# Transformer layer: windowed attention, dense feed-forward and top-two routed expert feed-forward

A Trainium2 kernel in raw Bass, and a series of changes to it. Each change is traced through the code, then its result is given.

The kernel first normalises the input in eight groups of 512 rows: rows are loaded into two halves of `xg`, stored to `xn_dram`, copied to `xn`, transposed into PSUM, copied to `xt` and multiplied by the gate weights into `bank[4]`. The vector engine then picks two experts per row, and the GpSimd engine scatters the rows into per-expert slots of `xs_dram`. Meanwhile a dense loop of eight turns runs windowed attention and a feed-forward network, in which most float32 operands are split into a high and a low part and multiplied in three passes. A later loop over 39 blocks runs the routed experts, and their rows are added to the dense result. Each engine has its own program, and counting semaphores such as `xt_copied`, `s_free`, `t_free`, `m_full` and `m_free` order the hand-overs of buffers and banks.

## The inputs

The reference program's inputs, by name, type and shape:

~~~text
L0_attn_x: float32 [1, 4096, 256]
L0_attn_Wq: float32 [256, 256]
L0_attn_bq: float32 [256]
L0_attn_Wk: float32 [256, 256]
L0_attn_bk: float32 [256]
L0_attn_Wv: float32 [256, 256]
L0_attn_bv: float32 [256]
L0_attn_Wo: float32 [256, 256]
L0_attn_bo: float32 [256]
L0_attn_gamma: float32 [256]
L0_attn_beta: float32 [256]
L0_attn_W1: float32 [256, 1024]
L0_attn_b1: float32 [1024]
L0_attn_W2: float32 [1024, 256]
L0_attn_b2: float32 [256]
L0_ffn_gate_w: float32 [8, 256]
L0_ffn_gate_b: float32 [8]
L0_ffn_up_w: float32 [8, 816, 256]
L0_ffn_up_b: float32 [8, 816]
L0_ffn_gp_w: float32 [8, 816, 256]
L0_ffn_gp_b: float32 [8, 816]
L0_ffn_down_w: float32 [8, 256, 816]
L0_ffn_down_b: float32 [8, 256]
~~~

## The kernel

This version passes the check below. Parts that the changes do not touch are left out, as marked.

~~~python
import concourse.bass as bass
from concourse import mybir
from contextlib import ExitStack
import numpy as np
F32, F32R = mybir.dt.float32, mybir.dt.float32r
I32, U32, BF16 = mybir.dt.int32, mybir.dt.uint32, mybir.dt.bfloat16
ALU, ACT, AX = mybir.AluOpType, mybir.ActivationFunctionType, mybir.AxisListType
ds = bass.ds
P = 128
S, D, H, DH, WIN = 4096, 256, 8, 32, 64
KC = D // P
F1 = 4 * D
FC1 = F1 // P
E, F = 8, 816
NT = S // P
GT = 4
GN = GT * P
NG = S // GN
WT = GT + 1
WN = WT * P
PADROWS = S + 2 * WIN
BT = 2 * P
NB = (2 * S - E) // BT + E
SLOTS = NB * BT
REC = D + 2
FCH = 7
FR = F - (FCH - 1) * P
GRW = WIN + FR
GUC = 2 * KC * P
GUW = (FCH - 1) * GUC + KC * GRW
DWW = FCH * D
BIW = 2 * FCH
EPS = 1e-5
SCALE = float(DH) ** -0.5
NEG = -1e30
C_ID, C_MID, C_LAST, C_FIRST, C_TRI, C_ONE = 0, 128, 384, 640, 896, 1024
C_REV, C_TOK, C_BLK, C_EPS, C_HOT = 1152, 1160, 1192, 1192 + NB, 1193 + NB
C_W = C_HOT + 1
# ... lines 39 to 54 left out
PROJ_X = ["XT0", "XT1", "XT2"]
PROJ = ["Q0", "Q1", "K0", "K1", "K2", "K3"] + [f"V{j}" for j in range(WT)]
TURN = (["O0", "O1", "OT0", "A0", "O2", "OT1", "A1", "O3", "OT2", "A2"] + PROJ_X + ["OT3", "A3"] + PROJ
        + ["X0", "X1"] + [f"F{c}" for c in range(FC1)] + ["Y0", "Y1"])
LEAD = PROJ_X + PROJ
LAST = [u for u in TURN if u not in LEAD]
HI = ("XT", "OT", "Q", "K", "X")
assert len(TURN) % 2 == 0 and len(LEAD) % 2 == 0
ROUTE_EXP, ROUTE_PICKS = 14, 15
def m_use(name, g, last=False):
    if g is None:
        n = LEAD.index(name)
        return n % 2, n // 2
    n = (LAST if last else TURN).index(name)
    return n % 2, g * (len(TURN) // 2) + (len(LEAD) + n) // 2
def hi_use(name, g, last=False):
    def before(uses):
        return sum(u.startswith(HI) for u in uses)
    if g is None:
        return before(LEAD[:LEAD.index(name)])
    uses = LAST if last else TURN
    return g * before(TURN) + before(LEAD) + before(uses[:uses.index(name)])
def program(nc, x, wq, wk, wv, wo, w1, w2, gate, rows, cols, gu_rec, dw_rec, bi_rec, const, out):
    xn_dram = nc.dram_tensor("xn_dram", (PADROWS, D), F32, kind="Internal").ap()
    xs_dram = nc.dram_tensor("xs_dram", (SLOTS, REC), F32, kind="Internal").ap()
    y_dram = nc.dram_tensor("y_dram", (2 * S, D), F32, kind="Internal").ap()
    with ExitStack() as ctx:
        def sems(names):
            return [ctx.enter_context(nc.semaphore(n)) for n in names.split()]
        def phase():
            stack = ExitStack()
            def tile(name, shape, dtype=F32):
                return stack.enter_context(nc.sbuf_tensor(name, [P, *shape] if isinstance(shape, list) else shape, dtype))
            return stack, tile
        bank = [ctx.enter_context(nc.psum_tensor(f"bank{i}", [P, 512], F32)) for i in range(8)]
# ... lines 90 to 198 left out
        DENSE = [(wq, wq_s, KC, D), (wk, wk_s, KC, D), (wv, wv_s, KC, D), (wo, wo_s, KC, D), (w1, w1_s, KC, F1), (w2, w2_s, FC1, D)]
        passed = dict(zip((mybir.EngineType.SP, mybir.EngineType.Pool, mybir.EngineType.DVE), sems("passed_sp passed_pool passed_dve")))
        def one(ap):
            return ap.rearrange("p o d -> p (o d)")
        def spread(ap, shape):
            return ap.rearrange("p (n o) -> p n o", o=1).to_broadcast(shape)
        def across(ap, shape):
            return ap.rearrange("p (o n) -> p o n", o=1).to_broadcast(shape)
        def wait_dense_done(eng):
            b, n = m_use("Y1", NG - 1, True)
            eng.wait_ge(m_free[b], n + 1)
            for k in range(2):
                eng.wait_ge(scattered[k], 16 * NT)
        def ring(c):
            return c % 3 if c < FCH - 1 else 3
        def before(b, c):
            n = FCH * b + (c - 2 if 3 <= c < FCH - 1 else c - 3 if c < 3 else 0)
            return None if isinstance(b, int) and n <= 0 else n
        def settle(eng):
            eng.sem_inc(passed[eng.engine])
        def through(b, p, n):
            return (b - p) * (n // 2) + n
        def blocks_of(eng, body):
            body(0, 0)
            body(1, 1)
            with eng.Fori(0, (NB - 3) // 2) as i:
                body(i * 2 + 2, 0)
                body(i * 2 + 3, 1)
            body(NB - 1, (NB - 1) % 2)
        block = ctx.enter_context(nc.Block())
        @block.sync
        def _(sp):
# ... lines 231 to 238 left out
            def store_xn(g, par):
                sp.wait_ge(xn_ready, g * GT + GT)
                settle(sp)
                sp.dma_start(xn_dram[ds(g * GN + WIN, GN), :].rearrange("(t p) d -> p t d", p=P), xg[:, par]).then_inc(xn_stored, 16)
            with sp.Fori(0, NG // 2 - 1) as i:
                for par in range(2):
                    g = i * 2 + par
                    store_xn(g, par)
                    sp.wait_ge(xn_stored, g * 16 + 16)
                    settle(sp)
                    sp.wait_ge(xn_kept, g + 1)
                    settle(sp)
                    sp.wait_ge(xt_full, g + 1)
                    settle(sp)
                    sp.dma_start(xg[:, par], x_g[ds(g + 2, 1)].rearrange("o p t d -> p (o t) d")).then_inc(xg_loaded[par], 16)
            for g in (NG - 2, NG - 1):
                store_xn(g, g % 2)
            sp.wait_ge(zrec_ready, 2)
            sp.dma_start(xn_dram[0:WIN, :], zrec[0:WIN, 0:D]).then_inc(pads_filled, 16)
            sp.dma_start(xn_dram[WIN + S:PADROWS, :], zrec[0:WIN, 0:D]).then_inc(pads_filled, 16)
            sp.dma_start(xs_dram.rearrange("(n p) c -> p n c", p=P), across(zrec[:, :], [P, SLOTS // P, REC])).then_inc(xs_filled, 16)
            sp.wait_ge(pads_filled, 32)
            sp.wait_ge(xn_stored, 16 * NG)
            sp.wait_ge(slots_ready, 1)
            sp.wait_ge(wraw_split, len(DENSE))
            def load_group(g):
                sp.dma_start(xwin[:, :, :], xn_dram[ds(g * GN, WN), :].rearrange("(t p) d -> p t d", p=P)).then_inc(win_loaded, 16)
            def load_residual(g):
                sp.dma_start(xres[:, :, :], x_g[ds(g, 1)].rearrange("o p t d -> p (o t) d")).then_inc(xres_loaded, 16)
            load_group(0)
            load_residual(0)
            b, n = m_use("XT2", None)
            sp.wait_ge(m_full[b], n + 1)
            settle(sp)
            load_group(1)
            with sp.Fori(0, NG - 2) as g:
                b, n = m_use("XT2", g)
                sp.wait_ge(m_full[b], n + 1)
                settle(sp)
                load_group(g + 2)
                b, n = m_use("Y1", g)
                sp.wait_ge(m_free[b], n + 1)
                settle(sp)
                load_residual(g + 1)
            b, n = m_use("Y1", NG - 2)
            sp.wait_ge(m_free[b], n + 1)
            settle(sp)
            load_residual(NG - 1)
            wait_dense_done(sp)
            sp.wait_ge(xs_filled, 16)
            def load_gu(b, p, wait=True):
                if wait:
                    sp.wait_ge(gu_split, (b - 1) * FCH)
                settle(sp)
                e = sp.value_load(blk_e[0:1, ds(b, 1)], min_val=0, max_val=E - 1)
                sp.dma_start(raw_gu[:, p], gu_rec[ds(e, 1)].rearrange("o p w -> p (o w)")).then_inc(gu_loaded[p], 16)
                if wait:
                    sp.wait_ge(ct_full, b - 1)
                    settle(sp)
                    sp.wait_ge(y_kept, (b - 1) * 2)
                    settle(sp)
                sp.dma_start(xr[:, p], xs_dram[ds(b * BT, BT), :].rearrange("(t p) c -> p t c", p=P)).then_inc(xr_loaded[p], 16)
            def load_dw(b, p, wait=True):
                if wait:
                    sp.wait_ge(dw_split, (b - 1) * FCH)
                settle(sp)
                e = sp.value_load(blk_e[0:1, ds(b, 1)], min_val=0, max_val=E - 1)
                sp.dma_start(raw_dw[:, p], dw_rec[ds(e, 1)].rearrange("o p w -> p (o w)")).then_inc(dw_loaded[p], 16)
            def load_bias(b, p, wait=True):
                if wait:
                    sp.wait_ge(z_ready, (b - 1) * FCH)
                settle(sp)
                e = sp.value_load(blk_e[0:1, ds(b, 1)], min_val=0, max_val=E - 1)
                sp.dma_start(bias[:, p], bi_rec[ds(e, 1)].rearrange("o p w -> p (o w)")).then_inc(bi_loaded[p], 16)
# ... lines 313 to 328 left out
            def load_rows(g, p):
                for k in range(2):
                    sp.dma_start(yg[:, p, k], y_dram[ds(g * GN + k * S, GN), :].rearrange("(t p) d -> p t d", p=P)).then_inc(yg_loaded[p], 16)
            def store_out(g):
                sp.wait_ge(sum_2, g + 1)
                settle(sp)
                sp.dma_start(out_g[ds(g, 1)].rearrange("o p t d -> p (o t) d"), xn[:, ds(g * GT, GT), :]).then_inc(out_stored, 16)
            load_rows(0, 0)
            load_rows(1, 1)
            with sp.Fori(0, NG // 2 - 1) as i:
                for p in range(2):
                    store_out(i * 2 + p)
                    load_rows(i * 2 + (p + 2), p)
            store_out(NG - 2)
            store_out(NG - 1)
            sp.wait_ge(out_stored, 16 * NG)
        @block.gpsimd
        def _(pool):
            def load_dense(n):
                src, _, chunks, width = DENSE[n]
                if n >= 2:
                    pool.wait_ge(wraw_split, n - 1)
                pool.dma_start(wraw[:, n % 2, 0:chunks * width].rearrange("p (c n) -> p c n", c=chunks),
                               src.rearrange("(c p) n -> p c n", p=P)).then_inc(wraw_loaded[n % 2], 16)
            load_dense(0)
            nc.gpsimd.memset(zrec[:, :], 0.0).then_inc(zrec_ready, 1)
            pool.wait_ge(zrec_ready, 1)
            nc.gpsimd.iota(zrec[:, D:D + 1].bitcast(I32), [[0, 1]], base=2 * S, channel_multiplier=1).then_inc(zrec_ready, 1)
            for n, (_, dst, chunks, width) in enumerate(DENSE):
                if n + 1 < len(DENSE):
                    load_dense(n + 1)
                pool.wait_ge(wraw_loaded[n % 2], 16 * (n // 2 + 1))
                w = wraw[:, n % 2, 0:chunks * width]
                hi, lo = (dst[:, part].rearrange("p c n -> p (c n)") for part in range(2))
                nc.gpsimd.tensor_copy(hi, w).then_inc(wraw_hi, 1)
                pool.wait_ge(wraw_hi, n + 1)
                nc.gpsimd.tensor_tensor(lo, w, hi.bitcast(F32), ALU.subtract).then_inc(wraw_split, 1)
            pool.wait_ge(xs_filled, 16)
            pool.wait_ge(slots_ready, 1)
            pool.wait_ge(xn_kept, NG)
            with pool.Fori(0, NT // 2) as i:
                for k in range(2):
                    pool.wait_ge(scattered[k], i * 32)
                settle(pool)
                for par in range(2):
                    t = i * 2 + par
                    for k in range(2):
                        index = sidx[:, 2 * par + k:2 * par + k + 1]
                        nc.gpsimd.tensor_copy(stage[:, par, k, 0:D], one(xn[:, ds(t, 1), :])).then_inc(staged, 1)
                        nc.gpsimd.tensor_copy(stage[:, par, k, D:REC], one(meta[:, k, ds(t, 1), :])).then_inc(staged, 1)
                        nc.gpsimd.tensor_copy(index, slot[:, k, ds(t, 1)]).then_inc(staged, 1)
                        pool.wait_ge(staged, t * 6 + (3 * k + 3))
                        settle(pool)
                        nc.gpsimd.indirect_dma_start(xs_dram, bass.IndirectOffsetOnAxis(index, 0), stage[:, par, k, :], None).then_inc(scattered[k], 16)
            def residual(g):
                pool.wait_ge(xres_loaded, g * 16 + 16)
                for j in range(GT):
                    pool.wait_ge(x2_ready, g * GT + (j + 1))
                    nc.gpsimd.tensor_tensor(xres[:, j, :], xres[:, j, :], x2[:, j, :], ALU.add).then_inc(x2_half, 1)
                    pool.wait_ge(x2_half, g * GT + (j + 1))
                    nc.gpsimd.tensor_tensor(xres[:, j, :], xres[:, j, :], b2_b, ALU.add).then_inc(x2_summed, 1)
            pool.wait_ge(small_loaded, 16 * 8)
            with pool.Fori(0, NG) as g:
                residual(g)
            wait_dense_done(pool)
            for p in range(2):
                nc.gpsimd.memset(ht[:, p, 1, FCH - 1, :].bitcast(F32), 0.0).then_inc(pad_low, 1)
            pool.wait_ge(pad_low, 2)
            def keep_meta(b, p):
                pool.wait_ge(xr_loaded[p], through(b, p, 16))
                if not isinstance(b, int) or b >= 2:
                    pool.wait_ge(y_sent[p], (b - p) * 16)
                    pool.wait_ge(y_ready, b - 1)
                settle(pool)
                nc.gpsimd.tensor_copy(dest[:, 2 * p:2 * p + 2], xr[:, p, :, D].bitcast(U32)).then_inc(y_kept, 1)
                nc.gpsimd.tensor_copy(wgt[:, p, :], xr[:, p, :, D + 1]).then_inc(y_kept, 1)
            def dw_low(b, p, c):
                cs = slice(c * D, (c + 1) * D)
                pool.wait_ge(dw_hi, b * FCH + (c + 1))
                nc.gpsimd.tensor_tensor(dw_s[:, 1, cs], raw_dw[:, p, cs], dw_s[:, 0, cs].bitcast(F32), ALU.subtract).then_inc(dw_split, 1)
            def h_low(b, p, c):
                m = P if c < FCH - 1 else FR
                pool.wait_ge(hhi_ready, b * FCH + (c + 1))
                nc.gpsimd.tensor_tensor(ht[0:m, p, 1, c, :], hf[0:m, ring(c), :], ht[0:m, p, 0, c, :].bitcast(F32), ALU.subtract).then_inc(h_split, 1)
            def send(b, p):
                pool.wait_ge(y_ready, b + 1)
                settle(pool)
                for t in range(2):
                    index = dest[:, 2 * p + t:2 * p + t + 1]
                    nc.gpsimd.indirect_dma_start(y_dram, bass.IndirectOffsetOnAxis(index, 0), ys[:, p, t, :], None,
                                                 bounds_check=2 * S - 1, oob_is_err=False).then_inc(y_sent[p], 16)
            def body(b, p):
                keep_meta(b, p)
                for c in range(FCH):
                    if not isinstance(b, int) or b >= 1:
                        dw_low(b - 1, 1 - p, c)
                    h_low(b, p, c)
                if not isinstance(b, int) or b >= 1:
                    send(b - 1, 1 - p)
            blocks_of(pool, body)
            for c in range(FCH):
                dw_low(NB - 1, (NB - 1) % 2, c)
            send(NB - 1, (NB - 1) % 2)
        @block.scalar
        def _(act):
            def sqrt_group(g, par):
                act.wait_ge(stats_ready, g * GT + GT)
                nc.scalar.activation(sd[:, par], mv[:, par, :, 1], ACT.Sqrt, bias=eps).then_inc(sd_ready, 1)
            def copy_group(g, par, pair):
                act.wait_ge(xn_ready, g * GT + GT)
                nc.scalar.activation(xn[:, ds(g * GT, GT), :], xg[:, par], ACT.Copy).then_inc(xn_kept, 1)
                act.wait_ge(xt_full, g + 1)
                act.wait_ge(gate_full, pair * 2)
                for k in range(KC):
                    nc.scalar.activation(xt[:, par, k, :], bank[2 * par + k][:, :], ACT.Copy).then_inc(xt_copied, 1)
            act.wait_ge(const_loaded, 16)
            with act.Fori(0, NG // 2) as i:
                for par in range(2):
                    sqrt_group(i * 2 + par, par)
                    copy_group(i * 2 + par, par, i)
            act.wait_ge(route, ROUTE_EXP)
            nc.scalar.activation(rt[8][:, :, :], rt[7][:, :, :], ACT.Exp).then_inc(route_exp, 1)
            nc.scalar.activation(r1[6][:, :], r1[5][:, :], ACT.Exp).then_inc(route_exp, 1)
            def full(name, g, last=False):
                b, n = m_use(name, g, last)
                act.wait_ge(m_full[b], n + 1)
                return m_bank[b]
            def window_hi(g):
                for n in range(3):
                    w = BT if n < 2 else P
                    bk = full(f"XT{n}", g)
                    nc.scalar.activation(xw_h[:, :, n * BT:n * BT + w], bk[:, :].rearrange("p (k c) -> p k c", k=KC)[:, :, 0:w], ACT.Copy).then_inc(m_hi, 1)
            def q_hi(g):
                for c in range(KC):
                    bk = full(f"Q{c}", g)
                    nc.scalar.activation(q_h[:, c, :], bk[:, :], ACT.Identity, bias=col[:, c:c + 1]).then_inc(m_hi, 1)
            def k_hi(g):
                for n in range(4):
                    c, half = n // 2, n % 2
                    bk = full(f"K{n}", g)
                    nc.scalar.activation(k_h[:, c, half * WN // 2:(half + 1) * WN // 2], bk[:, 0:WN // 2], ACT.Identity, bias=col[:, 2 + c:3 + c]).then_inc(m_hi, 1)
            def probs(g, j):
                act.wait_ge(neg_max, g * GT + (j + 1))
                for r in range(4):
                    for c in range(KC):
                        h = r + 4 * c
                        nc.scalar.activation(sm[:, j % 2, h, :], sm[:, j % 2, h, :], ACT.Exp, bias=nmx[:, j % 2, h:h + 1], scale=SCALE,
                                             accum_out=sums[:, j % 2, h:h + 1]).then_inc(probs_ready, 1)
            def pt_copy(g, j):
                for u in (1, 3):
                    act.wait_ge(t_full[1], (g * GT + j) * 2 + (u // 2 + 1))
                    nc.scalar.activation(pt[:, 1].rearrange("p a n -> p (a n)"), t_bank[1][:, :], ACT.Copy).then_inc(t_free[1], 1)
            def ot_hi(g, j, last):
                bk = full(f"OT{j}", g, last)
                nc.scalar.activation(ot_h[:, :, :].rearrange("p k n -> p (k n)"), bk[:, 0:D], ACT.Copy).then_inc(m_hi, 1)
            def x2_hi(g, last):
                for n in range(2):
                    bk = full(f"X{n}", g, last)
                    nc.scalar.activation(x2t_h[:, :, n * BT:(n + 1) * BT], bk[:, :].rearrange("p (k c) -> p k c", k=KC), ACT.Copy).then_inc(m_hi, 1)
            def gelu(g, last):
                for c in range(FC1):
                    bk = full(f"F{c}", g, last)
                    b, n = m_use(f"F{c}", g, last)
                    if c >= 2:
                        act.wait_ge(gelu_split, g * FC1 + (c - 1))
                    nc.scalar.activation(h1[:, c % 2, :], bk[:, :], ACT.Gelu, bias=col[:, 4 + c:5 + c]).then_inc(m_free[b], 1)
                    act.wait_ge(m_free[b], n + 1)
                    nc.scalar.activation(h_h[:, c, :], h1[:, c % 2, :], ACT.Copy).then_inc(gelu_hi, 1)
            act.wait_ge(small_loaded, 16 * 8)
            window_hi(None)
            q_hi(None)
            k_hi(None)
            def turn(g, last):
                probs(g, 0)
                probs(g, 1)
                pt_copy(g, 0)
                probs(g, 2)
                pt_copy(g, 1)
# ... lines 507 to 515 left out
                if not last:
                    q_hi(g)
                act.wait_ge(ln_stats, g * GT + GT)
                nc.scalar.activation(sd2[:, :], mv2[:, :, 1], ACT.Sqrt, bias=eps).then_inc(ln_sd, 1)
                if not last:
                    k_hi(g)
                x2_hi(g, last)
                gelu(g, last)
            with act.Fori(0, NG - 1) as g:
                turn(g, False)
            turn(NG - 1, True)
            wait_dense_done(act)
            def rows_hi(b, p):
                act.wait_ge(ct_full, b + 1)
                nc.scalar.activation(xt_h[:, p], bank[4][:, :].rearrange("p (k c) -> p k c", k=KC), ACT.Copy).then_inc(ct_hi, 1)
            def gate_bias(b, p, c):
                act.wait_ge(gu_full, b * FCH + (c + 1))
                if c < FCH - 1:
                    nc.scalar.activation(gs[:, ring(c), :], bank[ring(c)][:, 0:BT], ACT.Identity, bias=bias[:, p, c:c + 1]).then_inc(gs_ready, 1)
                else:
                    nc.scalar.activation(gs[WIN:WIN + FR, 3, :], bank[3][0:FR, 0:BT], ACT.Identity, bias=bias[0:FR, p, c:c + 1]).then_inc(gs_ready, 1)
            def silu(b, p, c):
                m = P if c < FCH - 1 else FR
                act.wait_ge(z_ready, b * FCH + (c + 1))
                n = before(b, c)
                if n is not None:
                    act.wait_ge(h_split, n)
                nc.scalar.activation(hf[0:m, ring(c), :], z[0:m, ring(c), :], ACT.Silu).then_inc(hf_ready, 1)
                if c == 0 and (not isinstance(b, int) or b >= 2):
                    act.wait_ge(y_full, b - 1)
                act.wait_ge(hf_ready, b * FCH + (c + 1))
                nc.scalar.activation(ht[0:m, p, 0, c, :], hf[0:m, ring(c), :], ACT.Copy).then_inc(hhi_ready, 1)
            def body(b, p):
                act.wait_ge(bi_loaded[p], through(b, p, 16))
                for c in range(FCH + 1):
                    if c < FCH:
                        gate_bias(b, p, c)
                    if c >= 1:
                        silu(b, p, c - 1)
                if not isinstance(b, int) or b < NB - 1:
                    rows_hi(b + 1, 1 - p)
            act.wait_ge(pad_high, 2)
            rows_hi(0, 0)
            blocks_of(act, body)
        @block.vector
        def _(dve):
            dve.wait_ge(const_loaded, 16)
            with dve.Fori(0, NG // 2) as i:
                for par in range(2):
                    g = i * 2 + par
# ... lines 566 to 568 left out
                    dve.wait_ge(stats6, g * GT + GT)
                    settle(dve)
                    for t in range(GT):
                        nc.vector.bn_aggr(mv[:, par, t, :], st6[:, par, t, :]).then_inc(stats_ready, 1)
# ... lines 573 to 577 left out
                                                ALU.subtract, ALU.mult).then_inc(xn_ready, 1)
            steps = [0]
            def link(ins):
                steps[0] += 1
                ins.then_inc(route, 1)
                dve.wait_ge(route, steps[0])
            big, tok = [P, NT, E], [P, NT]
            rev = across(cst[:, C_REV:C_REV + E], big)
            logits, one1, one2 = rt[0], rt[2], rt[6]
            dve.wait_ge(gate_full, NG)
            dve.wait_ge(small_loaded, 16 * 8)
            link(nc.vector.tensor_tensor(logits[:, :, :], bank[4][:, 0:NT * E].rearrange("p (t e) -> p t e", e=E), across(gb_b[:, :], big), ALU.add))
            def pick(values, top, sel, scratch, index):
                link(nc.vector.tensor_reduce(top[:, :], values[:, :, :], AX.X, ALU.max))
                link(nc.vector.tensor_tensor(scratch[:, :, :], values[:, :, :], spread(top[:, :], big), ALU.is_equal))
                link(nc.vector.tensor_tensor(scratch[:, :, :], scratch[:, :, :], rev, ALU.mult))
                link(nc.vector.tensor_reduce(index[:, :], scratch[:, :, :], AX.X, ALU.max))
                link(nc.vector.tensor_tensor(sel[:, :, :], spread(index[:, :], big), rev, ALU.is_equal))
            pick(logits, r1[0], one1, rt[1], r1[1])
# ... lines 597 to 642 left out
            def full(name, g, last=False):
                b, n = m_use(name, g, last)
                dve.wait_ge(m_full[b], n + 1)
                if name.startswith(HI):
                    dve.wait_ge(m_hi, hi_use(name, g, last) + 1)
                return m_bank[b], m_free[b]
            def window_lo(g):
                for n in range(3):
                    w = BT if n < 2 else P
                    bk, free = full(f"XT{n}", g)
                    cs = slice(n * BT, n * BT + w)
                    nc.vector.tensor_tensor(xw_l[:, :, cs], bk[:, :].rearrange("p (k c) -> p k c", k=KC)[:, :, 0:w], xw_h[:, :, cs].bitcast(F32), ALU.subtract).then_inc(free, 1)
            def q_lo(g):
                for c in range(KC):
                    bk, free = full(f"Q{c}", g)
                    nc.vector.scalar_tensor_tensor(q_l[:, c, :], bk[:, :], col[:, c:c + 1], q_h[:, c, :].bitcast(F32), ALU.add, ALU.subtract).then_inc(free, 1)
            def k_lo(g):
                for n in range(4):
                    c, half = n // 2, n % 2
                    bk, free = full(f"K{n}", g)
                    cs = slice(half * WN // 2, (half + 1) * WN // 2)
                    nc.vector.scalar_tensor_tensor(k_l[:, c, cs], bk[:, 0:WN // 2], col[:, 2 + c:3 + c], k_h[:, c, cs].bitcast(F32), ALU.add, ALU.subtract).then_inc(free, 1)
            def v_copy(g):
                for j in range(WT):
                    bk, free = full(f"V{j}", g)
                    nc.vector.tensor_tensor(v[:, j, :], bk[:, 0:D], bv_b, ALU.add).then_inc(free, 1)
            def maxima(g, j, mask):
                for r in range(4):
                    dve.wait_ge(s_full[r], g * GT + (j + 1))
                    settle(dve)
                    for c in range(KC):
                        h = r + 4 * c
                        nc.vector.tensor_tensor_reduce(out=sm[:, j % 2, h, :], in0=s_bank[r][:, c * 2 * P:(c + 1) * 2 * P], in1=mask, scale=1.0,
                                                             scalar=-3e38, op0=ALU.add, op1=ALU.max, accum_out=mx[:, j % 2, h:h + 1]).then_inc(s_free[r], 1)
                for r in range(4):
                    dve.wait_ge(s_free[r], (g * GT + (j + 1)) * KC)
                nc.vector.tensor_scalar(nmx[:, j % 2, :], mx[:, j % 2, :], -SCALE, None, ALU.mult).then_inc(neg_max, 1)
            def pt_copy(g, j):
                for u in (0, 2):
                    dve.wait_ge(t_full[0], (g * GT + j) * 2 + (u // 2 + 1))
                    nc.vector.tensor_copy(pt[:, 0].rearrange("p a n -> p (a n)"), t_bank[0][:, :]).then_inc(t_free[0], 1)
            def normalise(g, j, last):
                dve.wait_ge(probs_ready, (g * GT + (j + 1)) * H)
                nc.vector.reciprocal(rsum[:, :], sums[:, j % 2, :]).then_inc(rsum_ready, 1)
                bk, free = full(f"O{j}", g, last)
                dve.wait_ge(rsum_ready, g * GT + (j + 1))
                nc.vector.tensor_tensor(on[:, j % 2, :].rearrange("p (h d) -> p h d", d=DH), bk[:, 0:D].rearrange("p (h d) -> p h d", d=DH),
                                        spread(rsum[:, :], [P, H, DH]), ALU.mult).then_inc(free, 1)
            def ot_lo(g, j, last):
                bk, free = full(f"OT{j}", g, last)
                nc.vector.tensor_tensor(ot_l[:, :, :].rearrange("p k n -> p (k n)"), bk[:, 0:D], ot_h[:, :, :].rearrange("p k n -> p (k n)").bitcast(F32), ALU.subtract).then_inc(free, 1)
            def add_attention(g, j, last):
# ... lines 695 to 702 left out
                dve.wait_ge(ln6, n)
                settle(dve)
                nc.vector.bn_aggr(mv2[:, j, :], st2[:, j, :]).then_inc(ln_stats, 1)
            def layernorm(g):
# ... lines 707 to 715 left out
            def x2_lo(g, last):
                for n in range(2):
                    bk, free = full(f"X{n}", g, last)
                    cs = slice(n * BT, (n + 1) * BT)
                    nc.vector.tensor_tensor(x2t_l[:, :, cs], bk[:, :].rearrange("p (k c) -> p k c", k=KC), x2t_h[:, :, cs].bitcast(F32), ALU.subtract).then_inc(free, 1)
            def gelu_lo(g):
                for c in range(FC1):
                    dve.wait_ge(gelu_hi, g * FC1 + (c + 1))
                    nc.vector.tensor_tensor(h_l[:, c, :], h1[:, c % 2, :], h_h[:, c, :].bitcast(F32), ALU.subtract).then_inc(gelu_split, 1)
            def dense_sum(g, last):
                for k in range(2):
                    dve.wait_ge(scattered[k], g * (16 * GT) + 16 * GT)
                for n in range(2):
                    dve.wait_ge(x2_summed, g * GT + (2 * n + 2))
                    bk, free = full(f"Y{n}", g, last)
                    nc.vector.tensor_tensor(xn[:, ds(g * GT + 2 * n, 2), :], bk[:, :].rearrange("p (t d) -> p t d", t=2), xres[:, 2 * n:2 * n + 2, :], ALU.add).then_inc(free, 1)
            dve.wait_ge(xn_stored, 16 * NG)
            dve.wait_ge(wraw_split, len(DENSE))
            dve.wait_ge(slots_ready, 1)
            nc.vector.tensor_copy(mask0[:, :], cst[:, C_FIRST:C_FIRST + 2 * P]).then_inc(mask_set, 1)
            window_lo(None)
            q_lo(None)
            k_lo(None)
            v_copy(None)
            mid, end = cst[:, C_MID:C_MID + 2 * P], cst[:, C_LAST:C_LAST + 2 * P]
            def turn(g, last):
# ... lines 742 to 774 left out
                dense_sum(g, last)
            with dve.Fori(0, NG - 1) as g:
                turn(g, False)
            turn(NG - 1, True)
            wait_dense_done(dve)
            for p in range(2):
                nc.vector.tensor_copy(ht[:, p, 0, FCH - 1, :], cst[:, C_HOT:C_HOT + 1].to_broadcast([P, BT])).then_inc(pad_high, 1)
            def gu_cols(c):
                return slice(c * GUC, (c + 1) * GUC if c < FCH - 1 else GUW)
            def gu_high(b, p, c):
                if c == 0:
                    dve.wait_ge(gu_loaded[p], through(b, p, 16))
                    if not isinstance(b, int) or b >= 2:
                        dve.wait_ge(gu_full, (b - 1) * FCH)
                nc.vector.tensor_copy(gu_s[:, p, 0, gu_cols(c)], raw_gu[:, p, gu_cols(c)]).then_inc(gu_hi, 1)
            def gu_low(b, p, c):
                dve.wait_ge(gu_hi, b * FCH + (c + 1))
                nc.vector.tensor_tensor(gu_s[:, p, 1, gu_cols(c)], raw_gu[:, p, gu_cols(c)], gu_s[:, p, 0, gu_cols(c)].bitcast(F32), ALU.subtract).then_inc(gu_split, 1)
            def dw_high(b, p, c):
                if c == 0:
                    dve.wait_ge(dw_loaded[p], through(b, p, 16))
                    if not isinstance(b, int) or b >= 1:
                        dve.wait_ge(y_full, b)
                cs = slice(c * D, (c + 1) * D)
                nc.vector.tensor_copy(dw_s[:, 0, cs], raw_dw[:, p, cs]).then_inc(dw_hi, 1)
# ... lines 800 to 810 left out
            def rows_lo(b, p):
                dve.wait_ge(ct_hi, b + 1)
                nc.vector.tensor_tensor(xt_l[:, p], bank[4][:, :].rearrange("p (k c) -> p k c", k=KC), xt_h[:, p].bitcast(F32), ALU.subtract).then_inc(ct_split, 1)
# ... lines 814 to 844 left out
            def add_rows(g, p, n):
                dve.wait_ge(yg_loaded[p], n * 32 + 32)
                span = xn[:, ds(g * GT, GT), :]
                nc.vector.tensor_tensor(span, span, yg[:, p, 0], ALU.add).then_inc(sum_1, 1)
                dve.wait_ge(sum_1, g + 1)
                nc.vector.tensor_tensor(span, span, yg[:, p, 1], ALU.add).then_inc(sum_2, 1)
            with dve.Fori(0, NG // 2) as i:
                for p in range(2):
                    add_rows(i * 2 + p, p, i)
        @block.tensor
        def _(pe):
            def passes(dst, lhs, rhs, start, stop):
                nc.tensor.matmul(dst, lhs[0], rhs[0], start=start, stop=False)
                nc.tensor.matmul(dst, lhs[0], rhs[1], start=False, stop=False)
                return nc.tensor.matmul(dst, lhs[1], rhs[0], start=False, stop=stop)
            pe.wait_ge(const_loaded, 16)
            pe.wait_ge(small_loaded, 16 * 8)
            with pe.Fori(0, NG // 2) as i:
                for par in range(2):
                    g = i * 2 + par
                    pe.wait_ge(xn_ready, g * GT + GT)
                    pe.wait_ge(xt_copied, i * 4)
                    for k in range(KC):
                        for t in range(GT):
                            ins = nc.tensor.transpose(bank[2 * par + k][:, t * P:(t + 1) * P], xg[:, par, t, k * P:(k + 1) * P], ident)
                    ins.then_inc(xt_full, 1)
                    pe.wait_ge(xt_copied, g * 2 + 2)
                    for t in range(GT):
                        for k in range(KC):
                            ins = nc.tensor.matmul(bank[4][:, ds(g * (GT * E) + t * E, E)], xt[:, par, k, t * P:(t + 1) * P], gate_s[:, k, :],
                                                   start=(k == 0), stop=(k == KC - 1))
                    ins.then_inc(gate_full, 1)
            pe.wait_ge(route, ROUTE_PICKS)
            picks = rt[9][:, :, :].rearrange("p t e -> p (t e)")
            nc.tensor.matmul(bank[5][:, 0:NT * E], cst[:, C_TRI:C_TRI + P], picks, start=True, stop=True)
            nc.tensor.matmul(bank[5][:, NT * E:2 * NT * E], cst[:, C_ONE:C_ONE + P], picks, start=True, stop=True).then_inc(counts_full, 1)
            def take(name, g, last=False, after=()):
                b, n = m_use(name, g, last)
                for other in after:
                    bo, no = m_use(other, g, last)
                    if bo != b:
                        pe.wait_ge(m_free[bo], no + 1)
                if not isinstance(n, int) or n > 0:
                    pe.wait_ge(m_free[b], n)
                return m_bank[b], m_full[b]
            def parts(w, k, cs):
                return [w[:, part, k, cs] for part in range(2)]
            def pair(h, l, *at):
                return [h[at], l[at]]
            def window(g, n_loaded):
# ... lines 895 to 901 left out
            def project(g):
                every = slice(None)
                for c in range(KC):
                    bk, full = take(f"Q{c}", g, False, ("XT2",) if c == 0 else ("XT1",))
                    for k in range(KC):
                        ins = passes(bk[:, :], parts(wq_s, k, slice(c * P, (c + 1) * P)), pair(xw_h, xw_l, every, k, slice(WIN, WIN + GN)), k == 0, k == KC - 1)
                    ins.then_inc(full, 1)
                for n in range(4):
                    c, half = n // 2, n % 2
                    bk, full = take(f"K{n}", g)
                    for k in range(KC):
                        ins = passes(bk[:, 0:WN // 2], parts(wk_s, k, slice(c * P, (c + 1) * P)),
                                     pair(xw_h, xw_l, every, k, slice(half * WN // 2, (half + 1) * WN // 2)), k == 0, k == KC - 1)
                    ins.then_inc(full, 1)
                for j in range(WT):
                    bk, full = take(f"V{j}", g)
                    for k in range(KC):
                        ins = passes(bk[:, 0:D], pair(xw_h, xw_l, every, k, slice(j * P, (j + 1) * P)), parts(wv_s, k, every), k == 0, k == KC - 1)
                    ins.then_inc(full, 1)
            def scores(g, j):
                for r in range(4):
                    pe.wait_ge(s_free[r], (g * GT + j) * KC)
                    rows = slice(r * DH, (r + 1) * DH)
                    for c in range(KC):
                        ins = passes(s_bank[r][:, c * 2 * P:(c + 1) * 2 * P], pair(q_h, q_l, rows, c, slice(j * P, (j + 1) * P)),
                                     pair(k_h, k_l, rows, c, slice(j * P, (j + 2) * P)), True, True)
                    ins.then_inc(s_full[r], 1)
            def attend(g, j, last):
                o, o_full = take(f"O{j}", g, last)
                def turn_probs(r):
                    pe.wait_ge(probs_ready, (g * GT + j) * H + (2 * r + 2))
                    pe.wait_ge(t_free[r % 2], (g * GT + j) * 2 + r // 2)
                    for c in range(KC):
                        for kb in range(2):
                            ins = nc.tensor.transpose(t_bank[r % 2][:, (2 * c + kb) * P:(2 * c + kb + 1) * P], sm[:, j % 2, r + 4 * c, kb * P:(kb + 1) * P], ident)
                    ins.then_inc(t_full[r % 2], 1)
                def times_v(r):
                    pe.wait_ge(t_free[r % 2], (g * GT + j) * 2 + (r // 2 + 1))
                    for c in range(KC):
                        h = r + 4 * c
                        for kb in range(2):
                            ins = nc.tensor.matmul(o[:, h * DH:(h + 1) * DH], pt[:, r % 2, 2 * c + kb, :], v[:, j + kb, h * DH:(h + 1) * DH],
                                                   start=(kb == 0), stop=(kb == 1))
                    return ins
                turn_probs(0)
                turn_probs(1)
                times_v(0)
# ... lines 949 to 953 left out
            def turn_o(g, j, last):
                bk, full = take(f"OT{j}", g, last, (f"O{j}",))
                for k in range(KC):
                    ins = nc.tensor.transpose(bk[:, k * P:(k + 1) * P], on[:, j % 2, k * P:(k + 1) * P], ident)
                ins.then_inc(full, 1)
            def out_project(g, j, last):
                bk, full = take(f"A{j}", g, last, (f"OT{j}",))
                every = slice(None)
                for k in range(KC):
                    ins = passes(bk[:, 0:D], pair(ot_h, ot_l, every, k, every), parts(wo_s, k, every), k == 0, k == KC - 1)
                ins.then_inc(full, 1)
            def turn_x2(g, last):
# ... lines 966 to 972 left out
            def feed_forward(g, last):
                every = slice(None)
                for c in range(FC1):
                    bk, full = take(f"F{c}", g, last, ("X0", "X1") if c == 0 else ())
                    for k in range(KC):
                        ins = passes(bk[:, :], parts(w1_s, k, slice(c * P, (c + 1) * P)), pair(x2t_h, x2t_l, every, k, every), k == 0, k == KC - 1)
                    ins.then_inc(full, 1)
                for n in range(2):
                    bk, full = take(f"Y{n}", g, last)
                    for j in range(2 * n, 2 * n + 2):
                        for c in range(FC1):
                            if n == 0 and j == 0:
                                pe.wait_ge(gelu_split, g * FC1 + (c + 1))
                            ins = passes(bk[:, (j % 2) * D:(j % 2 + 1) * D], pair(h_h, h_l, every, c, slice(j * P, (j + 1) * P)), parts(w2_s, c, every), c == 0, c == FC1 - 1)
                    ins.then_inc(full, 1)
            pe.wait_ge(slots_ready, 1)
# ... lines 989 to 1051 left out
            def body(b, p):
                gate_up(b, p)
                if not isinstance(b, int) or b < NB - 1:
                    turn_rows(b + 1, 1 - p)
                if not isinstance(b, int) or b >= 1:
                    down(b - 1, 1 - p)
# ... lines 1058 to 1060 left out
def kernel(**inputs):
# ... lines 1062 to 1064 left out
    def attn(n):
        return a["L0_attn_" + n]
# ... lines 1067 to 1098 left out
    for name, v in named:
        v = np.ascontiguousarray(v)
        arrays[f"in_{name}_dram"] = v
        args.append(nc.dram_tensor(f"in_{name}_dram", v.shape, mybir.dt.from_np(v.dtype), kind="ExternalInput").ap())
    args.append(nc.dram_tensor("out_0_dram", (S, D), F32, kind="ExternalOutput").ap())
# ... lines 1104 to 1107 left out
~~~

## The check

Each version is built for the chip and then run in the instruction-level simulator with its race detector on. The run must end, and the outputs must be finite and agree with the reference within bounds. A version can fail by a data race (a PSUM bank conflict among them), a semaphore race, a deadlock, NaN or inf, wrong values, a read of memory that it has not written, or a refusal by the build. The simulator fills memory that was never written with NaN and refuses most reads of bytes that still belong to an earlier tile.

## Change 1, to the kernel above

~~~diff
--- before.py
+++ after.py
@@ -367,9 +367,6 @@
             pool.wait_ge(slots_ready, 1)
             pool.wait_ge(xn_kept, NG)
             with pool.Fori(0, NT // 2) as i:
-                for k in range(2):
-                    pool.wait_ge(scattered[k], i * 32)
-                settle(pool)
                 for par in range(2):
                     t = i * 2 + par
                     for k in range(2):
@@ -380,6 +377,9 @@
                         pool.wait_ge(staged, t * 6 + (3 * k + 3))
                         settle(pool)
                         nc.gpsimd.indirect_dma_start(xs_dram, bass.IndirectOffsetOnAxis(index, 0), stage[:, par, k, :], None).then_inc(scattered[k], 16)
+                for k in range(2):
+                    pool.wait_ge(scattered[k], i * 32 + 32)
+                settle(pool)
             def residual(g):
                 pool.wait_ge(xres_loaded, g * 16 + 16)
                 for j in range(GT):
@@ -438,9 +438,10 @@
                 act.wait_ge(xn_ready, g * GT + GT)
                 nc.scalar.activation(xn[:, ds(g * GT, GT), :], xg[:, par], ACT.Copy).then_inc(xn_kept, 1)
                 act.wait_ge(xt_full, g + 1)
-                act.wait_ge(gate_full, pair * 2)
+                act.wait_ge(gate_full, pair * 2 + 2)
                 for k in range(KC):
                     nc.scalar.activation(xt[:, par, k, :], bank[2 * par + k][:, :], ACT.Copy).then_inc(xt_copied, 1)
+            act.sem_inc(xt_copied, 4)
             act.wait_ge(const_loaded, 16)
             with act.Fori(0, NG // 2) as i:
                 for par in range(2):
@@ -494,6 +495,7 @@
                     nc.scalar.activation(h1[:, c % 2, :], bk[:, :], ACT.Gelu, bias=col[:, 4 + c:5 + c]).then_inc(m_free[b], 1)
                     act.wait_ge(m_free[b], n + 1)
                     nc.scalar.activation(h_h[:, c, :], h1[:, c % 2, :], ACT.Copy).then_inc(gelu_hi, 1)
+            act.sem_inc(t_free[1], 1)
             act.wait_ge(small_loaded, 16 * 8)
             window_hi(None)
             q_hi(None)
@@ -584,7 +586,7 @@
             big, tok = [P, NT, E], [P, NT]
             rev = across(cst[:, C_REV:C_REV + E], big)
             logits, one1, one2 = rt[0], rt[2], rt[6]
-            dve.wait_ge(gate_full, NG)
+            dve.wait_ge(gate_full, NG + 2)
             dve.wait_ge(small_loaded, 16 * 8)
             link(nc.vector.tensor_tensor(logits[:, :, :], bank[4][:, 0:NT * E].rearrange("p (t e) -> p t e", e=E), across(gb_b[:, :], big), ALU.add))
             def pick(values, top, sel, scratch, index):
@@ -920,7 +922,7 @@
                     ins.then_inc(full, 1)
             def scores(g, j):
                 for r in range(4):
-                    pe.wait_ge(s_free[r], (g * GT + j) * KC)
+                    pe.wait_ge(s_free[r], (g * GT + j) * KC + KC)
                     rows = slice(r * DH, (r + 1) * DH)
                     for c in range(KC):
                         ins = passes(s_bank[r][:, c * 2 * P:(c + 1) * 2 * P], pair(q_h, q_l, rows, c, slice(j * P, (j + 1) * P)),
@@ -930,13 +932,13 @@
                 o, o_full = take(f"O{j}", g, last)
                 def turn_probs(r):
                     pe.wait_ge(probs_ready, (g * GT + j) * H + (2 * r + 2))
-                    pe.wait_ge(t_free[r % 2], (g * GT + j) * 2 + r // 2)
+                    pe.wait_ge(t_free[r % 2], (g * GT + j) * 2 + (r // 2 + 1))
                     for c in range(KC):
                         for kb in range(2):
                             ins = nc.tensor.transpose(t_bank[r % 2][:, (2 * c + kb) * P:(2 * c + kb + 1) * P], sm[:, j % 2, r + 4 * c, kb * P:(kb + 1) * P], ident)
                     ins.then_inc(t_full[r % 2], 1)
                 def times_v(r):
-                    pe.wait_ge(t_free[r % 2], (g * GT + j) * 2 + (r // 2 + 1))
+                    pe.wait_ge(t_free[r % 2], (g * GT + j) * 2 + (r // 2 + 2))
                     for c in range(KC):
                         h = r + 4 * c
                         for kb in range(2):
~~~

The change moves the `scattered` waits to the loop's end, raises waits on `gate_full`, `s_free` and `t_free`, and adds scalar-engine increments of `xt_copied` and `t_free[1]`. Two things are to be checked: whether `gate_full`, `s_free` and `t_free[0]` can reach each raised count, and whether the tensor engine's waits on `xt_copied` still mean that `xt` is written and its banks are read.

`gate_full` gains 1 per group, eight in all, while `dve.wait_ge(gate_full, NG + 2)` asks for 10. `s_free[r]` rises in `maxima`, behind `s_full[r]`, which `scores` raises; the first `scores` now waits for `KC` = 2 ahead of that. `t_free[0]` rises in `pt_copy`, behind `t_full[0]`, which `turn_probs(0)` raises, and that call now first waits for 1. These three counts are out of reach, but each of those waits stands behind the engine's first loop over the groups.

Ahead of that loop the scalar engine adds 4 to `xt_copied`, and in it, ahead of its first copy into `xt`, it waits for `gate_full` to reach 2. At g = 0 the tensor engine transposes and meets `pe.wait_ge(xt_copied, g * 2 + 2)`: 2 against 4, passed with nothing copied. Its gate matmul reads `xt[:, 0]`, which the scalar engine cannot write until groups 0 and 1 have both added to `gate_full`.

The wait for `i * 4` is short too: at i = 1 the starting increment alone meets it. Group 0's read of never-written `xt` comes first.

Verdict: it reads memory that it has not written, or goes out of bounds.

Result: the version read memory that it had not written, or went out of bounds.

~~~text
RuntimeError: Attempt to read data for sbuf tensor xt (id: 26) accessed memory that's uninitialized
~~~

## Change 2, to the kernel above

~~~diff
--- before.py
+++ after.py
@@ -367,9 +367,6 @@
             pool.wait_ge(slots_ready, 1)
             pool.wait_ge(xn_kept, NG)
             with pool.Fori(0, NT // 2) as i:
-                for k in range(2):
-                    pool.wait_ge(scattered[k], i * 32)
-                settle(pool)
                 for par in range(2):
                     t = i * 2 + par
                     for k in range(2):
@@ -380,6 +377,9 @@
                         pool.wait_ge(staged, t * 6 + (3 * k + 3))
                         settle(pool)
                         nc.gpsimd.indirect_dma_start(xs_dram, bass.IndirectOffsetOnAxis(index, 0), stage[:, par, k, :], None).then_inc(scattered[k], 16)
+                for k in range(2):
+                    pool.wait_ge(scattered[k], i * 32 + 32)
+                settle(pool)
             def residual(g):
                 pool.wait_ge(xres_loaded, g * 16 + 16)
                 for j in range(GT):
@@ -438,9 +438,10 @@
                 act.wait_ge(xn_ready, g * GT + GT)
                 nc.scalar.activation(xn[:, ds(g * GT, GT), :], xg[:, par], ACT.Copy).then_inc(xn_kept, 1)
                 act.wait_ge(xt_full, g + 1)
-                act.wait_ge(gate_full, pair * 2)
+                act.wait_ge(gate_full, pair * 2 + 2)
                 for k in range(KC):
                     nc.scalar.activation(xt[:, par, k, :], bank[2 * par + k][:, :], ACT.Copy).then_inc(xt_copied, 1)
+            act.sem_inc(xt_copied, 4)
             act.wait_ge(const_loaded, 16)
             with act.Fori(0, NG // 2) as i:
                 for par in range(2):
@@ -494,6 +495,7 @@
                     nc.scalar.activation(h1[:, c % 2, :], bk[:, :], ACT.Gelu, bias=col[:, 4 + c:5 + c]).then_inc(m_free[b], 1)
                     act.wait_ge(m_free[b], n + 1)
                     nc.scalar.activation(h_h[:, c, :], h1[:, c % 2, :], ACT.Copy).then_inc(gelu_hi, 1)
+            act.sem_inc(t_free[1], 1)
             act.wait_ge(small_loaded, 16 * 8)
             window_hi(None)
             q_hi(None)
@@ -584,7 +586,7 @@
             big, tok = [P, NT, E], [P, NT]
             rev = across(cst[:, C_REV:C_REV + E], big)
             logits, one1, one2 = rt[0], rt[2], rt[6]
-            dve.wait_ge(gate_full, NG)
+            dve.wait_ge(gate_full, NG + 2)
             dve.wait_ge(small_loaded, 16 * 8)
             link(nc.vector.tensor_tensor(logits[:, :, :], bank[4][:, 0:NT * E].rearrange("p (t e) -> p t e", e=E), across(gb_b[:, :], big), ALU.add))
             def pick(values, top, sel, scratch, index):
@@ -675,7 +677,7 @@
                         nc.vector.tensor_tensor_reduce(out=sm[:, j % 2, h, :], in0=s_bank[r][:, c * 2 * P:(c + 1) * 2 * P], in1=mask, scale=1.0,
                                                              scalar=-3e38, op0=ALU.add, op1=ALU.max, accum_out=mx[:, j % 2, h:h + 1]).then_inc(s_free[r], 1)
                 for r in range(4):
-                    dve.wait_ge(s_free[r], (g * GT + (j + 1)) * KC)
+                    dve.wait_ge(s_free[r], (g * GT + (j + 1)) * KC + KC)
                 nc.vector.tensor_scalar(nmx[:, j % 2, :], mx[:, j % 2, :], -SCALE, None, ALU.mult).then_inc(neg_max, 1)
             def pt_copy(g, j):
                 for u in (0, 2):
@@ -729,6 +731,9 @@
                     dve.wait_ge(x2_summed, g * GT + (2 * n + 2))
                     bk, free = full(f"Y{n}", g, last)
                     nc.vector.tensor_tensor(xn[:, ds(g * GT + 2 * n, 2), :], bk[:, :].rearrange("p (t d) -> p t d", t=2), xres[:, 2 * n:2 * n + 2, :], ALU.add).then_inc(free, 1)
+            for r in range(4):
+                dve.sem_inc(s_free[r], KC)
+            dve.sem_inc(t_free[0], 1)
             dve.wait_ge(xn_stored, 16 * NG)
             dve.wait_ge(wraw_split, len(DENSE))
             dve.wait_ge(slots_ready, 1)
@@ -857,18 +862,19 @@
                 nc.tensor.matmul(dst, lhs[0], rhs[0], start=start, stop=False)
                 nc.tensor.matmul(dst, lhs[0], rhs[1], start=False, stop=False)
                 return nc.tensor.matmul(dst, lhs[1], rhs[0], start=False, stop=stop)
+            pe.sem_inc(gate_full, 2)
             pe.wait_ge(const_loaded, 16)
             pe.wait_ge(small_loaded, 16 * 8)
             with pe.Fori(0, NG // 2) as i:
                 for par in range(2):
                     g = i * 2 + par
                     pe.wait_ge(xn_ready, g * GT + GT)
-                    pe.wait_ge(xt_copied, i * 4)
+                    pe.wait_ge(xt_copied, i * 4 + 4)
                     for k in range(KC):
                         for t in range(GT):
                             ins = nc.tensor.transpose(bank[2 * par + k][:, t * P:(t + 1) * P], xg[:, par, t, k * P:(k + 1) * P], ident)
                     ins.then_inc(xt_full, 1)
-                    pe.wait_ge(xt_copied, g * 2 + 2)
+                    pe.wait_ge(xt_copied, g * 2 + 6)
                     for t in range(GT):
                         for k in range(KC):
                             ins = nc.tensor.matmul(bank[4][:, ds(g * (GT * E) + t * E, E)], xt[:, par, k, t * P:(t + 1) * P], gate_s[:, k, :],
@@ -920,7 +926,7 @@
                     ins.then_inc(full, 1)
             def scores(g, j):
                 for r in range(4):
-                    pe.wait_ge(s_free[r], (g * GT + j) * KC)
+                    pe.wait_ge(s_free[r], (g * GT + j) * KC + KC)
                     rows = slice(r * DH, (r + 1) * DH)
                     for c in range(KC):
                         ins = passes(s_bank[r][:, c * 2 * P:(c + 1) * 2 * P], pair(q_h, q_l, rows, c, slice(j * P, (j + 1) * P)),
@@ -930,13 +936,13 @@
                 o, o_full = take(f"O{j}", g, last)
                 def turn_probs(r):
                     pe.wait_ge(probs_ready, (g * GT + j) * H + (2 * r + 2))
-                    pe.wait_ge(t_free[r % 2], (g * GT + j) * 2 + r // 2)
+                    pe.wait_ge(t_free[r % 2], (g * GT + j) * 2 + (r // 2 + 1))
                     for c in range(KC):
                         for kb in range(2):
                             ins = nc.tensor.transpose(t_bank[r % 2][:, (2 * c + kb) * P:(2 * c + kb + 1) * P], sm[:, j % 2, r + 4 * c, kb * P:(kb + 1) * P], ident)
                     ins.then_inc(t_full[r % 2], 1)
                 def times_v(r):
-                    pe.wait_ge(t_free[r % 2], (g * GT + j) * 2 + (r // 2 + 1))
+                    pe.wait_ge(t_free[r % 2], (g * GT + j) * 2 + (r // 2 + 2))
                     for c in range(KC):
                         h = r + 4 * c
                         for kb in range(2):
~~~

The change gives `gate_full`, `xt_copied`, `s_free` and `t_free` a starting increment, raises waits on them, and moves the `scattered` waits to the loop's end. Two things are to be checked: whether every wait on these four is raised by exactly its semaphore's starting increment, and whether the moved `scattered` waits still keep `stage` and `sidx` unwritten until the scatters have read them.

`pe.sem_inc(gate_full, 2)` meets `pair * 2 + 2` and `NG + 2`. `act.sem_inc(xt_copied, 4)` meets `i * 4 + 4` and `g * 2 + 6`, which with two copies a group still mean 2i and g + 1 groups copied. Each `s_free[r]` starts at `KC` = 2, and the waits in `scores` and `maxima` both gain `KC`. `t_free[0]` and `t_free[1]` start at 1, and the waits in `turn_probs` and `times_v` are one higher. Each starting increment precedes the later ones in the same engine's program, so start plus n still means n real increments. The first waits for a free buffer, 2, 4, 2 and 1, are met by the start alone.

An iteration issues two scatters per k, worth 32. The wait for `i * 32 + 32` at its end is the (i + 1) * 32 that the next iteration used to ask for at its top. It counts every scatter issued so far, so `stage` and `sidx` have been read. Inside one iteration, par and k select separate slots of `stage` and columns 0 to 3 of `sidx`. The last trip asks for 512, which 32 scatters per k supply.

Verdict: it passes the check.

Result: the version passed the check.

## Change 3, on top of change 2

~~~diff
--- before.py
+++ after.py
@@ -926,7 +926,7 @@
                     ins.then_inc(full, 1)
             def scores(g, j):
                 for r in range(4):
-                    pe.wait_ge(s_free[r], (g * GT + j) * KC + KC)
+                    pe.wait_ge(s_free[r], (g * GT + j) * KC)
                     rows = slice(r * DH, (r + 1) * DH)
                     for c in range(KC):
                         ins = passes(s_bank[r][:, c * 2 * P:(c + 1) * 2 * P], pair(q_h, q_l, rows, c, slice(j * P, (j + 1) * P)),
~~~

The change lowers the wait on `s_free[r]` in `scores` by `KC`, while the vector engine's starting increment of `KC` stays. Two things are to be checked: whether that wait means that `maxima` has read the previous scores out of `s_bank[r]`, and whether an earlier wait of the tensor engine, such as `probs_ready`, orders the new scores behind those reads.

`s_free[r]` starts at `KC` = 2, and `maxima` adds 2 for each query tile that it reads. For tile t = g * GT + j, `scores` now waits for 2t, which the start and the reads of t - 1 tiles supply. Tiles 0 to t - 2 are covered; tile t - 1, the one still in the bank, is not. At t = 1 the wait asks for 2, and the starting increment alone meets it.

The `probs_ready` wait stands in `turn_probs`, inside `attend`. The scalar engine's turn runs `probs(g, 1)` ahead of `pt_copy(g, 0)`, and `probs(g, 1)` needs the maxima of `scores(g, 1)`. `attend(g, 0)` needs that `pt_copy`, so `scores(g, 1)` precedes it, and no `probs_ready` wait lies between `scores(0, 0)` and `scores(0, 1)`.

The tensor engine thus writes tile 1 into `s_bank[0]`, unordered with the read of tile 0 that `s_full[0]` = 1 released in `maxima`. The Trainium skill's page "PSUM — Partial Sum Buffer" says that the hardware does not arbitrate two engines on one bank and quadrant. Read and write race.

Verdict: it fails with a data race.

Result: the version failed with a data race.

~~~text
PsumBankConflict: PSUM bank conflict (core 0): DVE READ(bank0) and the earlier PE WRITE(bank0) both use PSUM bank 0, partitions 0-31, and nothing orders them: the earlier instruction is PE instruction #236 and engine DVE is only synchronized with PE instructions through #212. Two engines may not access one 2048-byte PSUM bank within the same 32-partition quadrant at the same time, reads included and whether or not their bytes overlap (here partitions 0-127 on PE and 0-127 on DVE): the bank is one single-ported RAM per partition and the hardware does not arbitrate. On trn2 the NEFF runs to completion and NRT reports TRAINIUM_NC_ERROR_TYPE_PSUM_COLLISION (NRT_EXEC_COMPLETED_WITH_ERR, code 1004), a colliding read can return corrupted data and a colliding Activation or DVE write is mostly dropped; measured for every pairing of a PE write, an Activation read or write and a DVE read or write in one block, clean across quadrants and across banks. Order the two with a semaphore wait, or put them on different banks. (neuron-cc's scheduler fences such pairs, in a pass concourse does not run; Tile serializes the accesses to each PSUM bank.)
[cut]
~~~

## Change 4, on top of change 2

~~~diff
--- before.py
+++ after.py
@@ -936,13 +936,13 @@
                 o, o_full = take(f"O{j}", g, last)
                 def turn_probs(r):
                     pe.wait_ge(probs_ready, (g * GT + j) * H + (2 * r + 2))
-                    pe.wait_ge(t_free[r % 2], (g * GT + j) * 2 + (r // 2 + 1))
+                    pe.wait_ge(t_free[r % 2], (g * GT + j) * 2 + r // 2)
                     for c in range(KC):
                         for kb in range(2):
                             ins = nc.tensor.transpose(t_bank[r % 2][:, (2 * c + kb) * P:(2 * c + kb + 1) * P], sm[:, j % 2, r + 4 * c, kb * P:(kb + 1) * P], ident)
                     ins.then_inc(t_full[r % 2], 1)
                 def times_v(r):
-                    pe.wait_ge(t_free[r % 2], (g * GT + j) * 2 + (r // 2 + 2))
+                    pe.wait_ge(t_free[r % 2], (g * GT + j) * 2 + (r // 2 + 1))
                     for c in range(KC):
                         h = r + 4 * c
                         for kb in range(2):
~~~

The change lowers both `t_free` waits, in `turn_probs` and in `times_v`, by one, while the starting increments of `t_free[0]` and `t_free[1]` stay. Two things are to be checked: whether `times_v` reads `pt[:, r % 2]` only after the matching `pt_copy` has written it, and whether `turn_probs` overwrites `t_bank[r % 2]` only after the previous `pt_copy` has read it.

`pt_copy` on the vector engine writes `pt[:, 0]` and adds 1 to `t_free[0]`, which already starts at 1. `attend(0, 0)` runs `turn_probs(0)`, `turn_probs(1)`, `times_v(0)`. There `times_v(0)` waits for 0 * 2 + (0 // 2 + 1) = 1, and the starting increment meets it. The first copy can begin only after `turn_probs(0)` has raised `t_full[0]`, and it then has to move 512 columns out of `t_bank[0]`. No wait holds the tensor engine until that copy ends.

Its matmul therefore goes on to read `pt[:, 0, 0, :]` ahead of the write. On this first tile nothing has been stored in `pt` yet: the copy that is being overtaken is its first write, so the bytes read are not `pt`'s data at all.

`turn_probs` has the same fault. On the first tile, r = 2 waits for 0 * 2 + 1 = 1, also met by the start, so `t_bank[0]` can be overwritten before the copy has read it. That call comes behind `times_v(0)` in `attend`, so the read of unwritten `pt` is met first.

Verdict: it reads memory that it has not written, or goes out of bounds.

Result: the version read memory that it had not written, or went out of bounds.

~~~text
RuntimeError: Attempt to read data for sbuf tensor pt (id: 73) accessed memory that's potentially conflicting with
  - rt10 (line 87, 
~~~
